# A change to a kernel

A Trainium2 kernel in raw Bass. Each change is traced through the code before it is run; then its result is given, and at the end why.

## The inputs

From the reference program:

~~~python
kernel_name = 'mk_gnn_ffn_d1_gnn_r8_42f988'
_drawn_inputs = setup_inputs
def setup_inputs(seed: int=0):
    np.random.seed(seed)
    _w = jnp.asarray
    def _rec_inputs():
        import jax
        import jax.numpy as jnp
        _gk = jax.random.key(seed)
        x = -0.0006008 + 1.001 * jax.random.normal(jax.random.fold_in(_gk, 1), (6250, 256), jnp.float32)
        src = jax.random.randint(jax.random.fold_in(_gk, 2), (100000,), 0, 6250, jnp.int32)
        dst = jax.random.randint(jax.random.fold_in(_gk, 3), (100000,), 0, 6250, jnp.int32)
        _o = jnp.argsort(dst, stable=True)
        src = src[_o]
        dst = dst[_o]
        return (x, src, dst)
    x, src, dst = _rec_inputs()
    def _L0_gnn_setup():
        import jax, jax.numpy as jnp
        import numpy as np
        N_NODES = 1250
        key = jax.random.key(seed)
        k1, k2, k3, k4 = jax.random.split(key, 4)
        h = jax.random.normal(k1, (N_NODES, 256), dtype=jnp.float32)
        edge_index = jax.random.randint(k2, (2, 40000), 0, N_NODES, dtype=jnp.int64)
        W = jax.random.normal(k3, (256, 512), dtype=jnp.float32) * (1.0 / np.sqrt(512.0))
        b = jax.random.normal(k4, (256,), dtype=jnp.float32) * 0.01
        return {'h': h, 'edge_index': edge_index, 'W': W, 'b': b}
    _L0_gnn_all = _L0_gnn_setup()
    _L0_gnn_in = {k: v for k, v in _L0_gnn_all.items() if k in ('W', 'b')}
    del _L0_gnn_all
    def _L0_ffn_setup():
        import jax, jax.numpy as jnp
        import numpy as np
        E = 8
        K = 2
        D = 256
        H = 512
        DOUT = 256
        EPS = 1e-05
        key = jax.random.key(seed)
        ks = jax.random.split(key, 9)
        s = 0.02
        return {'x': jax.random.normal(ks[0], (4, 1024, D), jnp.float32), 'gamma': 1.0 + 0.05 * jax.random.normal(ks[1], (D,), jnp.float32), 'beta': 0.05 * jax.random.normal(ks[2], (D,), jnp.float32), 'Wr': 0.01 * jax.random.normal(ks[3], (D, E), jnp.float32), 'br': jnp.zeros((E,), jnp.float32), 'W1': s * jax.random.normal(ks[4], (E, D, H), jnp.float32), 'b1': s * jax.random.normal(ks[5], (E, H), jnp.float32), 'W2': s * jax.random.normal(ks[6], (E, H, DOUT), jnp.float32), 'b2': s * jax.random.normal(ks[7], (E, DOUT), jnp.float32)}
    _L0_ffn_all = _L0_ffn_setup()
    _L0_ffn_in = {k: v for k, v in _L0_ffn_all.items() if k in ('gamma', 'beta', 'Wr', 'br', 'W1', 'b1', 'W2', 'b2')}
    del _L0_ffn_all
    return {'x': x, 'src': src, 'dst': dst, 'L0_gnn_W': _L0_gnn_in['W'], 'L0_gnn_b': _L0_gnn_in['b'], 'L0_ffn_gamma': _L0_ffn_in['gamma'], 'L0_ffn_beta': _L0_ffn_in['beta'], 'L0_ffn_Wr': _L0_ffn_in['Wr'], 'L0_ffn_br': _L0_ffn_in['br'], 'L0_ffn_W1': _L0_ffn_in['W1'], 'L0_ffn_b1': _L0_ffn_in['b1'], 'L0_ffn_W2': _L0_ffn_in['W2'], 'L0_ffn_b2': _L0_ffn_in['b2']}
def setup_inputs(seed=0):
    import zlib
    import numpy as np
    out = dict(_drawn_inputs(seed))
    spreads = {'L0_ffn_br': (0.0, 0.1)}
    factors = {'L0_gnn_b': 7.441,
     'L0_ffn_gamma': 7.443,
     'L0_ffn_beta': 6.444,
     'L0_ffn_b1': 8.0,
     'L0_ffn_b2': 5.237}
    for name, (base, spread) in spreads.items():
        noise = np.random.default_rng([zlib.crc32(name.encode()), seed]).standard_normal(out[name].shape)
        drawn = base * np.exp(spread * noise) if base else spread * noise
        out[name] = jnp.asarray(drawn.astype(out[name].dtype))
    for name, factor in factors.items():
        out[name] = (out[name] * factor).astype(out[name].dtype)
    return out
~~~

## The kernel

This version passes the check below. Parts that the changes do not touch are left out, as marked.

~~~python
from contextlib import ExitStack
import concourse.bass as bass
from concourse import mybir
F32 = mybir.dt.float32
BF16 = mybir.dt.bfloat16
I32 = mybir.dt.int32
U32 = mybir.dt.uint32
ALU = mybir.AluOpType
ACT = mybir.ActivationFunctionType
AX_X = mybir.AxisListType.X
ds = bass.ds
P = 128
CREDIT = 16
EPS = 1e-5
class Event:
    def __init__(self, nc, name, per=1, credit_by=None):
        self.sem = nc.alloc_semaphore(name)
        self.per, self.done, self.credit = per, 0, 0
        if credit_by is not None:
            self.credit = per
            credit_by.sem_inc(self.sem, per)
    def inc(self, instruction):
        instruction.then_inc(self.sem, 1)
        self.done += 1
        return self.done
    def wait(self, engine, n=None, round=0, back=0, apart=False):
        n = self.per if n is None else n
        value = round * self.per + (n + self.credit - back * self.per)
        if apart and not isinstance(round, int):
            value = engine.to_reg(value)
            engine.wait_ge(self.sem, 1)
        engine.wait_ge(self.sem, value)
class Chain(Event):
    def begin(self, round=0):
        self.done, self.round = 0, round
    def then(self, engine, instruction, apart=False):
        n = self.inc(instruction)
        self.wait(engine, n, self.round, apart=apart)
        return n
    def end(self):
        assert self.done == self.per, (self.done, self.per)
def build(nc, x, src, dst, gnn_w, gnn_b, gamma, beta, wr, br, w1, b1, w2, b2, out):
    pe, dve, act, pool, sp = nc.tensor, nc.vector, nc.scalar, nc.gpsimd, nc.sync
    N, D = x.shape
    (E,) = src.shape
    X, _, H = w1.shape
    DO = w2.shape[2]
    DC = D // P
    HC = H // P
    NT = -(-N // P)
    ET = -(-E // P)
    TAIL = N - (NT - 1) * P
    B = 7
    NB = NT // B
    assert NT == B * NB and NB % 2 == 1 and D == 256 and DO == D and H == 512 and X == 8
    SPR = 17
    STEPS = SPR * NT
    assert STEPS >= ET + NT - 1
    HALF = 9
    SB = STEPS // B
    assert SB * B == STEPS and SB <= P
    TABLE = STEPS - NT + 1
    FIRSTS = ET - 1
    ROW = D + 4
    QUEUE = (NT + 1) * P
    IDLE = X * QUEUE
    TRASH = IDLE + P
    QROWS = TRASH + 2 * P
    QUEUE_TILES = (2 * N + X * (P - 1)) // P
    PAIRS = -(-QUEUE_TILES // 2)
    QT = 2 * PAIRS + 4
    OUT_ROWS = out.shape[0]
    assert OUT_ROWS >= N + P and OUT_ROWS >= NT * P
    def sb(name, shape, dt=F32):
        return nc.alloc_sbuf_tensor(name, shape, dt)
    g_rows = nc.dram_tensor("g_rows", (NT * P, D), F32).ap()
    src_tab = nc.dram_tensor("src_tab", (TABLE * P,), I32).ap()
    dst_tab = nc.dram_tensor("dst_tab", (TABLE * P,), I32).ap()
    b1_new = nc.dram_tensor("b1_new", (X, H), F32).ap()
    queue = nc.dram_tensor("queue", (QROWS, ROW), F32).ap()
    w1_sb = sb("w1_sb", [P, X, DC, H])
    region = sb("region", [P, X * HC * DO])
    xall = sb("xall", [P, NT, D])
    GW = D + 1
    acc = sb("acc", [P, NT * GW])
    acc3 = acc[:, :].rearrange("p (t c) -> p t c", t=NT)
    pay = sb("pay", [P, 2, B, ROW])
    pairbuf = sb("pairbuf", [P, 4, D])
    rowsb, trsb = pairbuf[:, 0:2, :], pairbuf[:, 2:4, :]
    wgt = sb("wgt", [P, 2 * DC, D])
    ident = sb("ident", [P, P])
    ones = sb("ones", [P, P])
    tri_b = sb("tri_b", [P, P], BF16)
    ones_b = sb("ones_b", [P, P], BF16)
    iota = sb("iota", [P, P])
    pcol = sb("pcol", [P, 1])
    pcol_i = sb("pcol_i", [P, 1], I32)
    gb_row = sb("gb_row", [1, D])
    n_row = sb("n_row", [1, STEPS], I32)
    mv = sb("mv", [P, B, 2])
    rstd = sb("rstd", [P, NT])
    nmr = sb("nmr", [P, NT])
    b1_col = sb("b1_col", [P, X * HC])
    b1_sb = sb("b1_sb", [X * HC, P])
    stats = sb("stats", [P, B, 6])
    sd = sb("sd", [P, B])
    idx_a = sb("idx_a", [P, HALF], I32)
    idx_b = sb("idx_b", [P, SPR - HALF], I32)
    wr_sb = sb("wr_sb", [P, DC, X])
    br_row = sb("br_row", [1, X])
    gam = sb("gam", [P, DC])
    bet = sb("bet", [P, DC])
    def at(base, offset, *shape):
        n = 1
        for s in shape:
            n *= s
        v = base[:, offset:offset + n]
        if len(shape) == 2:
            v = v.rearrange("p (a b) -> p a b", a=shape[0])
        return v, offset + n
    pay_flat = pay[:, :, :, :].rearrange("p a b c -> p (a b c)")
    fst_i, o = at(region, 0, FIRSTS)
# ... lines 123 to 128 left out
    RELW = STEPS + SPR
    assert o <= X * HC * DO - RELW
    rel, _ = at(region, X * HC * DO - RELW, RELW)
    grow, o = at(region, 0, SPR, GW)
    hot_a, o = at(region, o, HALF, P)
    hot_b, o = at(region, o, SPR - HALF, P)
    assert o <= X * HC * DO - RELW
    w2_sb = region[:, :].rearrange("p (e k o) -> p e k o", e=X, k=HC)
    iota_i, o = at(pay_flat, 0, STEPS)
    iota_f, o = at(pay_flat, o, STEPS)
# ... lines 139 to 142 left out
    pad_i = pairbuf[:, 0:4, :].rearrange("p a b -> p (a b)")[0:1, 0:8 * P].rearrange("p (a b) -> p a b", a=2).bitcast(I32)
    w1_flat = w1_sb[:, :, :, :].rearrange("p e c h -> p (e c h)")
    stage = [at(w1_flat, k * B * D, B, D)[0] for k in range(2)]
    LATE = -(-2 * B * D // (DC * H))
    psum = [nc.alloc_psum_tensor(f"psum{n}", [P, 512], F32) for n in range(8)]
    def sem(name):
        return nc.alloc_semaphore(name)
    c_dve = Chain(nc, "c_dve")
    c_dve.begin()
    c_dve.per = 0
    c_pool = Chain(nc, "c_pool")
    c_pool.begin()
    c_pool.per = 0
    c_pe = Chain(nc, "c_pe")
    c_pe.begin()
    c_pe.per = 0
    c_act = Chain(nc, "c_act")
    c_act.begin()
    c_act.per = 0
    s_edges, s_fst, s_small, s_gw, s_w1 = (sem(n) for n in ("s_edges", "s_fst", "s_small", "s_gw", "s_w1"))
    act.dma_start(src_tab[0:E], src[:]).then_inc(s_edges, 16)
    act.dma_start(dst_tab[0:E], dst[:]).then_inc(s_edges, 16)
    act.dma_start(fst_i[0:1, :], dst[P:E:P].unsqueeze(0), allow_slow_non_contiguous=True).then_inc(s_fst, 16)
    act.dma_start(wg_sb[:, :, :], gnn_w.rearrange("(o p) i -> p o i", p=P)).then_inc(s_gw, 16)
    act.dma_start(gb_row[:, :], gnn_b.unsqueeze(0)).then_inc(s_small, 16)
    act.dma_start(gam[:, :], gamma.rearrange("(c p) -> p c", p=P), allow_slow_non_contiguous=True).then_inc(s_small, 16)
    act.dma_start(bet[:, :], beta.rearrange("(c p) -> p c", p=P), allow_slow_non_contiguous=True).then_inc(s_small, 16)
    act.dma_start(wr_sb[:, :, :], wr.rearrange("(c p) e -> p c e", p=P)).then_inc(s_small, 16)
    act.dma_start(br_row[:, :], br.unsqueeze(0)).then_inc(s_small, 16)
    act.dma_start(b1_sb[:, :], b1.rearrange("e (k p) -> (e k) p", p=P)).then_inc(s_small, 16)
    pool.iota(iota_i, [[1, STEPS]], channel_multiplier=0)
    t_iota = c_pool.inc(pool.iota(pcol_i[:, :], [[0, 1]], channel_multiplier=1))
    step_i = sb("step_i", [P, B], I32)
    t_step = c_pool.inc(pool.iota(step_i[:, :], [[SB, B]], channel_multiplier=1))
    t_zeros = c_pool.inc(pool.memset(acc[:, :], 0.0))
    PADN = TABLE * P - E
    dve.memset(pad_i[:, 0, :], 0)
    t_pad = c_dve.inc(dve.memset(pad_i[:, 1, :], 2 * NT * P))
    c_dve.wait(sp, t_pad)
    sp.dma_start(src_tab[E:E + PADN].unsqueeze(0), pad_i[:, 0, 0:PADN]).then_inc(s_edges, 16)
    sp.dma_start(dst_tab[E:E + PADN].unsqueeze(0), pad_i[:, 1, 0:PADN]).then_inc(s_edges, 16)
    t_tail = c_dve.inc(dve.memset(xall[96:P, NT - 1, :], 0.0))
    dve.memset(ones[:, :], 1.0)
    dve.memset(ones_b[:, :], 1.0)
# ... lines 187 to 189 left out
    c_dve.then(dve, dve.tensor_copy(pcol[:, :], pcol_i[:, :]))
    dve.tensor_scalar(ident[:, :], iota[:, :], pcol[:, 0:1], None, ALU.is_equal)
    bound = sb("bound", [P, 1])
    dve.tensor_scalar(bound[:, :], pcol[:, :], float(P), float(P), ALU.mult, ALU.add)
    t_const = c_dve.inc(dve.tensor_scalar(tri_b[:, :], iota[:, :], pcol[:, 0:1], None, ALU.is_gt))
    s_x, s_tail = [sem("s_x0"), sem("s_x1")], sem("s_tail")
    for b in range(NB):
        if b == 1:
            c_dve.wait(sp, t_tail)
            sp.dma_start(xall[0:TAIL, NT - 1, :], x[(NT - 1) * P:N, :]).then_inc(s_tail, 16)
        if b >= 2:
            sp.wait_ge(s_x[b % 2], 16 * (b // 2))
        t0, t1 = b * B, min((b + 1) * B, NT - 1)
        sp.dma_start(xall[:, t0:t1, :], x[t0 * P:t1 * P, :].rearrange("(t p) d -> p t d", p=P)).then_inc(s_x[b % 2], 16)
    for e in range(LATE, X):
        sp.dma_start(w1_sb[:, e, :, :], w1[e].rearrange("(c p) h -> p c h", p=P)).then_inc(s_w1, 16)
    c_dve.wait(pe, t_const)
    pe.wait_ge(s_gw, 16)
    for c in range(2 * DC):
        for o_ in range(2):
            i = pe.transpose(psum[4 + c // 2][:, (c % 2) * D + o_ * P:(c % 2) * D + (o_ + 1) * P],
                             wg_sb[:, o_, c * P:(c + 1) * P], ident[:, :])
    t = c_pe.inc(i)
    c_pe.wait(dve, t)
    for g in range(DC):
        i = dve.tensor_copy(wgt[:, 2 * g:2 * g + 2, :].rearrange("p a b -> p (a b)"), psum[4 + g][:, :])
    t_wgt = c_dve.inc(i)
    dve.wait_ge(s_fst, 16)
    t_fst = c_dve.inc(dve.tensor_copy(fst_f[0:1, :], fst_i[0:1, :]))
    c_dve.wait(pe, t_fst)
    pe.matmul(psum[0][0:NT, 0:512], ones[0:1, 0:NT], fst_f[0:1, 0:512], start=True, stop=True)
    t = c_pe.inc(pe.matmul(psum[1][0:NT, 0:FIRSTS - 512], ones[0:1, 0:NT], fst_f[0:1, 512:FIRSTS], start=True, stop=True))
    c_pe.wait(dve, t)
    c_dve.wait(dve, t_const)
    dve.tensor_scalar(below[0:NT, 0:512], psum[0][0:NT, 0:512], bound[0:NT, 0:1], None, ALU.is_lt)
    c_dve.then(dve, dve.tensor_scalar(below[0:NT, 512:FIRSTS], psum[1][0:NT, 0:FIRSTS - 512], bound[0:NT, 0:1], None, ALU.is_lt))
    key = sb("key", [P, 1])
    c_dve.then(dve, dve.tensor_reduce(key[0:NT, :], below[0:NT, :], AX_X, ALU.add))
    c_dve.then(dve, dve.tensor_tensor(key[0:NT, :], key[0:NT, :], pcol[0:NT, :], ALU.add))
    t = c_dve.inc(dve.tensor_scalar(passed[0:NT, :], iota_f[0:NT, :], key[0:NT, 0:1], None, ALU.is_gt))
    c_dve.wait(pe, t)
    pe.matmul(psum[0][0:1, 0:512], ones[0:NT, 0:1], passed[0:NT, 0:512], start=True, stop=True)
    pe.matmul(psum[1][0:1, 0:STEPS - 512], ones[0:NT, 0:1], passed[0:NT, 512:STEPS], start=True, stop=True)
    for b in range(B):
        m = pe.matmul(psum[2][0:SB, b:b + 1], passed[0:NT, b * SB:(b + 1) * SB], ones[0:NT, 0:1], start=True, stop=True)
    t = c_pe.inc(m)
    c_pe.wait(dve, t)
    last = float(NT - 1)
    dve.tensor_scalar(n_row[0:1, 0:512], psum[0][0:1, 0:512], last, None, ALU.min)
    t_nrow = c_dve.inc(dve.tensor_scalar(n_row[0:1, 512:STEPS], psum[1][0:1, 0:STEPS - 512], last, None, ALU.min))
    n_col, step_col, e_col, e_idx = sb("n_col", [P, B]), sb("step_col", [P, B]), sb("e_col", [P, B]), sb("e_idx", [P, B], I32)
    c_pool.wait(dve, t_step)
    dve.tensor_copy(step_col[:, :], step_i[:, :])
    c_dve.then(dve, dve.tensor_scalar(n_col[0:SB, :], psum[2][0:SB, 0:B], last, None, ALU.min))
    c_dve.then(dve, dve.tensor_tensor(e_col[0:SB, :], step_col[0:SB, :], n_col[0:SB, :], ALU.subtract))
    t = c_dve.inc(dve.tensor_copy(e_idx[0:SB, :], e_col[0:SB, :]))
    t_ncol = c_dve.inc(dve.tensor_scalar(n_col[0:SB, :], n_col[0:SB, :], float(P), None, ALU.mult))
    c_dve.wait(pool, t)
    pool.wait_ge(s_edges, 64)
    s_tab = sem("s_tab")
    for k, tab in enumerate((src_tab, dst_tab)):
        tiles = tab.rearrange("(a b) -> a b", b=P)
        for b in range(B):
            pool.indirect_dma_start(tab_i[0:SB, k * B + b, :], None, tiles,
                                    bass.IndirectOffsetOnAxis(e_idx[0:SB, b:b + 1], 0)).then_inc(s_tab, 16)
    pool.wait_ge(s_tab, 16 * 2 * B)
    c_dve.wait(pool, t_ncol)
    c_pool.then(pool, pool.tensor_copy(tab_f[0:SB, :, :], tab_i[0:SB, :, :]))
    t_tabf = c_pool.inc(pool.tensor_tensor(tab_f[0:SB, B:2 * B, :], tab_f[0:SB, B:2 * B, :],
                                           n_col[0:SB, :].unsqueeze(2).broadcast_to([SB, B, P]), ALU.subtract))
    s_g = [sem("s_g0"), sem("s_g1")]
    ln = Chain(nc, "ln_dve", per=5)
    ln_sd = Event(nc, "ln_sd")
    n_h = Event(nc, "n_h", B)
    n_tr = Event(nc, "n_tr", B)
    n_cp = Event(nc, "n_cp", B)
    n_mm = Event(nc, "n_mm", B)
    n_g = Event(nc, "n_g", B)
    for k in range(2):
        act.sem_inc(s_g[k], CREDIT)
    def tile_stats(b, j):
        return dve.bn_stats(stats[:, j, :], xall[:, ds(b * B + j, 1), :].rearrange("p a d -> p (a d)"))
    def scales(b, stats_done):
        ln.begin(b)
        ln.then(dve, stats_done, apart=True)
        for j in range(B):
            i = dve.bn_aggr(mv[:, j, :], stats[:, j, :])
        ln.then(dve, i)
        t = ln.inc(dve.tensor_scalar(sd[:, :], mv[:, :, 1], EPS, None, ALU.add))
        ln.wait(act, t, b)
        ln_sd.inc(act.activation(sd[:, :], sd[:, :], ACT.Sqrt))
        ln_sd.wait(dve, 1, b)
        r = rstd[:, ds(b * B, B)]
        ln.then(dve, dve.reciprocal(r, sd[:, :]))
        ln.inc(dve.scalar_tensor_tensor(nmr[:, ds(b * B, B)], mv[:, :, 0], -1.0, r, ALU.mult, ALU.mult))
        ln.end()
    def norm(b, par, landed, staged):
        ln.wait(act, None, b)
        for j in range(B + 2):
            if j < B:
                if j >= 2:
                    n_tr.wait(act, j - 1, b)
                n_h.inc(act.activation(rowsb[:, j % 2, :], xall[:, ds(b * B + j, 1), :].rearrange("p a d -> p (a d)"), ACT.Identity,
                                       bias=nmr[:, ds(b * B + j, 1)], scale=rstd[:, ds(b * B + j, 1)]))
                n_h.wait(pe, j + 1, b)
                if j >= 2:
                    n_cp.wait(pe, j - 1, b)
                for c in range(DC):
                    i = pe.transpose(psum[j % 2][:, c * P:(c + 1) * P], rowsb[:, j % 2, c * P:(c + 1) * P], ident[:, :])
                n_tr.inc(i)
                n_tr.wait(dve, j + 1, b)
                if j >= 2:
                    n_mm.wait(dve, j - 1, b)
                n_cp.inc(dve.tensor_copy(trsb[:, j % 2, :], psum[j % 2][:, 0:D]))
            if landed is not None:
                if j == 0:
                    dve.wait_ge(s_x[1 - par], landed)
                if j < (B + 1) // 2:
                    for q in range(2 * j, min(2 * j + 2, B)):
                        last_stats = tile_stats(b + 1, q)
                elif j == (B + 1) // 2:
                    scales(b + 1, last_stats)
            if 1 <= j <= B:
                q = j - 1
                n_cp.wait(pe, q + 1, b)
                if q >= 2:
                    n_g.wait(pe, q - 1, b)
                for c in range(DC):
                    i = pe.matmul(psum[2 + q % 2][:, 0:D], trsb[:, q % 2, c * P:(c + 1) * P], wgt[:, DC + c, :],
                                  start=(c == 0), stop=(c == DC - 1))
                n_mm.inc(i)
            if j >= 2:
                q = j - 2
                if q == 0:
                    act.wait_ge(s_g[par], staged)
                n_mm.wait(act, q + 1, b)
                n_g.inc(act.copy(stage[par][:, q, :], psum[2 + q % 2][:, 0:D]))
        n_g.wait(act, B, b)
        act.dma_start(g_rows[ds(b * (B * P), B * P), :].rearrange("(t p) d -> p t d", p=P), stage[par]).then_inc(s_g[par], 16)
    dve.wait_ge(s_tail, 16)
    dve.wait_ge(s_x[0], 16)
    for j in range(B):
        i = tile_stats(0, j)
    scales(0, i)
    c_dve.wait(pe, t_wgt)
    dve.wait_ge(s_edges, 64)
    act.wait_ge(s_edges, 64)
    with nc.Fori(0, NB // 2) as r:
        norm(r * 2, 0, r * 16 + 16, r * 16 + CREDIT)
        norm(r * 2 + 1, 1, r * 16 + 32, r * 16 + CREDIT)
    c_pool.wait(pe, t_tabf)
    groups = [(0, 4), (4, B)]
    for k in range(2):
        for g, (lo, hi) in enumerate(groups):
            for b in range(lo, hi):
                i = pe.transpose(psum[4 + 2 * k + g][:, (b - lo) * SB:(b - lo + 1) * SB], tab_f[0:SB, k * B + b, :], ident[0:SB, 0:SB])
    t = c_pe.inc(i)
    norm(NB - 1, 0, None, 16 * (NB // 2) + CREDIT)
    c_pe.wait(dve, t)
    dve.memset(rel[:, STEPS:RELW], -1.0)
    dve.memset(srcs[:, STEPS:RELW], 0)
    for g, (lo, hi) in enumerate(groups):
        dve.tensor_copy(srcs[:, lo * SB:hi * SB], psum[4 + g][:, 0:(hi - lo) * SB])
        i = dve.tensor_copy(rel[:, lo * SB:hi * SB], psum[6 + g][:, 0:(hi - lo) * SB])
    t_rel = c_dve.inc(i)
    step_mm = Event(nc, "step_mm", SPR, credit_by=pe)
    step_add = Event(nc, "step_add", SPR, credit_by=dve)
# ... lines 357 to 364 left out
    own_add = Event(nc, "own_add", credit_by=dve)
    got = [sem(f"got{k}") for k in range(SPR)]
    BANKS = 4
    def one_hot(out_t, first, n):
        return dve.tensor_tensor(out_t, iota[:, :].unsqueeze(1).broadcast_to([P, n, P]),
                                 rel[:, ds(first, n)].unsqueeze(2).broadcast_to([P, n, P]), ALU.is_equal)
    c_dve.wait(dve, t_rel)
    t_ones = c_dve.inc(dve.memset(grow[:, :, D:GW], 1.0))
# ... lines 373 to 375 left out
    c_dve.wait(act, t_rel)
    idx_a_up.inc(act.copy(idx_a[:, :], srcs[:, 0:HALF]))
    idx_b_up.inc(act.copy(idx_b[:, :], srcs[:, HALF:SPR]))
    c_dve.wait(pe, t_ones)
    c_dve.wait(pool, t_rel)
    pool.wait_ge(s_g[0], 16 * (NB // 2 + 1) + CREDIT)
    pool.wait_ge(s_g[1], 16 * (NB // 2) + CREDIT)
    sp.wait_ge(s_g[0], 16 * (NB // 2 + 1) + CREDIT)
    sp.wait_ge(s_g[1], 16 * (NB // 2) + CREDIT)
    s_w1_late = sem("s_w1_late")
    for e in range(LATE):
        sp.dma_start(w1_sb[:, e, :, :], w1[e].rearrange("(c p) h -> p c h", p=P)).then_inc(s_w1_late, 16)
    pe.wait_ge(s_w1, 16 * (X - LATE))
    pe.wait_ge(s_small, 16 * 6)
    act.wait_ge(s_small, 16 * 6)
    dve.wait_ge(s_small, 16 * 6)
    for c in range(DC):
        pe.matmul(psum[6][0:1, 0:X], bet[:, c:c + 1], wr_sb[:, c, :], start=(c == 0), stop=False)
    pe.matmul(psum[6][0:1, 0:X], ones[0:1, 0:1], br_row[0:1, :], start=False, stop=True)
    for e in [*range(LATE, X), *range(LATE)]:
        if e == 0:
            pe.wait_ge(s_w1_late, 16 * LATE)
        for k in range(HC):
            for c in range(DC):
                i = pe.matmul(psum[7][:, e * HC + k:e * HC + k + 1], w1_sb[:, e, c, k * P:(k + 1) * P], bet[:, c:c + 1],
                              start=(c == 0), stop=(c == DC - 1))
    t = c_pe.inc(i)
    c_pe.wait(act, t)
    t_col = c_act.inc(act.copy(b1_col[:, :], psum[7][:, 0:X * HC]))
    c_act.wait(pe, t_col)
    t_b1 = c_pe.inc(pe.transpose(psum[6][0:X * HC, P:2 * P], b1_col[:, :], ident[:, :]))
    c_pe.wait(dve, t_b1)
    dve.tensor_copy(br_row[0:1, :], psum[6][0:1, 0:X])
    for c in range(DC):
        dve.tensor_scalar(wr_sb[:, c, :], wr_sb[:, c, :], gam[:, c:c + 1], None, ALU.mult)
    t_b1 = c_dve.inc(dve.tensor_tensor(b1_sb[:, :], b1_sb[:, :], psum[6][0:X * HC, P:2 * P], ALU.add))
    for e in range(X):
        for c in range(DC):
            i = act.mul(w1_sb[:, e, c, :], w1_sb[:, e, c, :], gam[:, c:c + 1])
    t_w1 = c_act.inc(i)
    s_b1 = sem("s_b1")
    c_dve.wait(sp, t_b1)
    sp.dma_start(b1_new.rearrange("e (k p) -> (e k) p", p=P), b1_sb[:, :]).then_inc(s_b1, 16)
    with nc.Fori(0, NT) as r:
        first = r * SPR
        hot_a_free, hot_b_free = HALF, SPR
        step_mm.wait(dve, hot_b_free, r, back=1)
        hot_b_up.inc(one_hot(hot_b, first + HALF, SPR - HALF))
        own_h.inc(act.activation(rowsb[:, 0, :], xall[:, ds(r, 1), :].rearrange("p a d -> p (a d)"), ACT.Identity,
                                 bias=nmr[:, ds(r, 1)], scale=rstd[:, ds(r, 1)]))
        for k in range(SPR):
            if k in (0, HALF):
                (idx_a_up if k < HALF else idx_b_up).wait(pool, 1, r)
            step_mm.wait(pool, k + 1, r, back=1, apart=True)
            idx = idx_a[:, k:k + 1] if k < HALF else idx_b[:, k - HALF:k - HALF + 1]
            pool.indirect_dma_start(grow[:, k, 0:D], None, g_rows, bass.IndirectOffsetOnAxis(idx, 0)).then_inc(got[k], 16)
            bank = psum[k % BANKS]
            pe.wait_ge(got[k], r * 16 + 16)
# ... lines 434 to 441 left out
            hot = hot_a[:, k, :] if k < HALF else hot_b[:, k - HALF, :]
            step_mm.inc(pe.matmul(bank[:, 0:GW], hot, grow[:, k, :], start=True, stop=True))
            window = dve.value_load(n_row[0:1, ds(first + k, 1)], min_val=0, max_val=NT - 1)
            sums = acc3[:, ds(window, 1), :].rearrange("p a c -> p (a c)")
# ... lines 446 to 525 left out
    BUFS = 3
# ... lines 527 to 541 left out
    SCATTERS = 16 * 2 * B
    ch = Chain(nc, "router_dve", per=18)
    def features(b, buf):
        g_st.begin(b)
        tile = lambda v, j: v[:, ds(b * B + j, 1), :].rearrange("p a d -> p (a d)")
# ... lines 547 to 550 left out
        g_st.wait(sp, t, b)
        sp.dma_start(out[ds(b * (B * P), B * P), :].rearrange("(t p) d -> p t d", p=P), xall[:, ds(b * B, B), :]).then_inc(s_out, 16)
        for j in range(B):
            i = dve.bn_stats(stats[:, j, :], tile(xall, j))
        g_st.then(dve, i, apart=True)
# ... lines 556 to 563 left out
        g_xh.wait(dve, 1, b, back=1)
# ... lines 565 to 569 left out
        g_sent.wait(act, 1, b, back=BUFS)
        for j in range(B):
            i = act.activation(payload[buf][:, j, 0:D], tile(xall, j), ACT.Identity, bias=nm[:, j:j + 1], scale=rr[:, j:j + 1])
        g_xh.inc(i)
    def logits(b, buf):
        g_xh.wait(pe, 1, b)
        for j in range(B + 1):
# ... lines 577 to 586 left out
            if j >= 1:
# ... lines 588 to 592 left out
                g_lg.inc(pe.matmul(cols, ones[0:1, :], br_row[0:1, :], start=False, stop=True))
    def route(b, buf):
        ch.begin(b)
        g_lg.wait(dve, B, b)
# ... lines 597 to 599 left out
        ch.then(dve, i, apart=True)
# ... lines 601 to 624 left out
        ch.then(dve, dve.tensor_tensor(wb, ex, wa, ALU.mult), apart=True)
# ... lines 626 to 638 left out
        ch.wait(pool, t, b)
        g_xh.wait(pool, 1, b, apart=True)
        for j in range(B):
            for s in range(2):
# ... lines 643 to 646 left out
        ch.end()
    c_dve.wait(pe, t_b1)
    g_sent.credit = BUFS
    sp.sem_inc(g_sent.sem, BUFS)
# ... lines 651 to 664 left out
    xt, hid, gel, ysb = [None] * 2, [None] * 2, [None] * 2, [None] * 2
    for p_ in range(2):
        qrow[p_], o = at(acc, o, ROW)
        xt[p_], o = at(acc, o, D)
# ... lines 669 to 674 left out
    begin, o = at(acc, o, QT)
# ... lines 676 to 684 left out
    pslot_i = sb("pslot_i", [P, X], I32)
    g_xt.wait(sp, B, NB - 1)
    s_b2 = sem("s_b2")
    sp.wait_ge(s_b1, 16)
    sp.dma_start(b1_bc, b1_new.unsqueeze(0).broadcast_to([P, X, H])).then_inc(s_b2, 16)
    sp.dma_start(b2_bc, b2.unsqueeze(0).broadcast_to([P, X, DO])).then_inc(s_b2, 16)
    c3 = Chain(nc, "c3")
    c3.begin()
# ... lines 693 to 716 left out
    c3.then(dve, dve.scalar_tensor_tensor(off_i, eq_, float(QUEUE), begin, ALU.mult, ALU.add))
    t_tab = c3.then(dve, dve.tensor_scalar(ew_i, eq_, float(X - 1), None, ALU.min))
    c3.wait(sp, t_tab)
    c3.wait(pe, t_tab)
# ... lines 721 to 723 left out
    for k in range(BUFS):
        sp.wait_ge(s_sc[k], SCATTERS * len(range(k, NB, BUFS)))
    f_tx = Event(nc, "f_tx")
    f_xt = Event(nc, "f_xt")
    f_m1 = Event(nc, "f_m1")
    f_hb = Event(nc, "f_hb")
# ... lines 730 to 734 left out
    f_sa = Event(nc, "f_sa", credit_by=pool)
    f_sa.credit = 2
    pool.sem_inc(f_sa.sem, 1)
    s_ld = [sem("s_ld0"), sem("s_ld1")]
    s_add = sem("s_add")
    w_chain = Chain(nc, "w_chain")
    y_chain = Chain(nc, "y_chain")
    tok_idx = sb("tok_idx", [P, 2], I32)
    XT, HID, HT, Y = (0, 1), (2, 3), (4, 5), (6, 7)
    def load_rows(j, par):
        row = sp.value_load(off_i[0:1, ds(j, 1)], min_val=0, max_val=IDLE)
        sp.dma_start(qrow[par], queue[ds(row, P), :]).then_inc(s_ld[par], 16)
    def rows_t(j, par, loads):
        pe.wait_ge(s_ld[par], loads)
        for c in range(DC):
            i = pe.transpose(psum[XT[par]][:, c * P:(c + 1) * P], qrow[par][:, c * P:(c + 1) * P], ident[:, :])
        f_tx.inc(i)
        f_tx.wait(dve, 1, j)
        f_xt.inc(dve.tensor_copy(xt[par], psum[XT[par]][:, 0:D]))
    def weights(j, par, loads):
        dve.wait_ge(s_ld[par], loads)
        dve.tensor_copy(tokens[:, ds(j, 1)], qrow[par][:, D:D + 1])
        w_chain.begin(j)
        w_chain.then(dve, dve.tensor_scalar(wcol[:, ds(j, 1)], qrow[par][:, D + 1:D + 2], eq_[:, ds(j, 1)],
                                            qrow[par][:, D + 2:D + 3], ALU.is_equal, ALU.mult))
        f_w.inc(dve.tensor_scalar(wcol[:, ds(j, 1)], wcol[:, ds(j, 1)], qrow[par][:, D + 3:D + 4], None, ALU.add))
    def layer1(j, par):
        expert = pe.value_load(ew_i[0:1, ds(j, 1)], min_val=0, max_val=X - 1)
        f_xt.wait(pe, 1, j)
        for c in range(DC):
            i = pe.matmul(psum[HID[par]][:, :], xt[par][:, c * P:(c + 1) * P],
                          w1_sb[:, ds(expert, 1), c, :].rearrange("p a h -> p (a h)"), start=(c == 0), stop=(c == DC - 1))
        f_m1.inc(i)
    def bias1(j, par):
        expert = dve.value_load(ew_i[0:1, ds(j, 1)], min_val=0, max_val=X - 1)
        f_m1.wait(dve, 1, j)
        f_hb.inc(dve.tensor_tensor(hid[par], psum[HID[par]][:, :],
                                   b1_bc[:, ds(expert, 1), :].rearrange("p a h -> p (a h)"), ALU.add))
    def next_load(j, par, after):
        f_w.wait(sp, 1, after)
        f_tx.wait(sp, 1, after, apart=True)
        load_rows(j, par)
    load_rows(0, 0)
    load_rows(1, 1)
    g_xt.wait(pe, B, NB - 1)
    g_rk.wait(pe, 1, NB - 1)
    ch.wait(pe, None, NB - 1)
    dve.wait_ge(s_b2, 32)
    for j in range(2):
        rows_t(j, j, 16)
        weights(j, j, 16)
        next_load(j + 2, j, j)
    c_act.wait(pe, t_w1)
    layer1(0, 0)
    bias1(0, 0)
    pe.wait_ge(s_w2, 16 * X)
    pool.wait_ge(s_out, 16 * (NB + 1))
    with nc.Fori(0, PAIRS) as r:
        for par in range(2):
            j = r * 2 + par
            f_hb.wait(pe, 1, j)
            for k in range(HC):
                i = pe.transpose(psum[HT[par]][:, k * P:(k + 1) * P], hid[par][:, k * P:(k + 1) * P], ident[:, :])
            f_th.inc(i)
            f_th.wait(act, 1, j)
# ... lines 800 to 804 left out
            f_ge.wait(pe, 1, j)
            for k in range(HC):
                i = pe.matmul(psum[Y[par]][:, 0:DO], gel[par][:, k * P:(k + 1) * P],
                              w2_sb[:, ds(expert_p, 1), k, :].rearrange("p a o -> p (a o)"), start=(k == 0), stop=(k == HC - 1))
            f_m2.inc(i)
            weights(j + 2, par, r * 16 + 32)
# ... lines 811 to 813 left out
            f_m2.wait(dve, 1, j)
            y_chain.begin(j)
            y_chain.then(dve, dve.tensor_tensor(ysb[par], psum[Y[par]][:, 0:DO],
                                                b2_bc[:, ds(expert_v, 1), :].rearrange("p a o -> p (a o)"), ALU.add))
            dve.tensor_copy(tok_idx[:, par:par + 1], tokens[:, ds(j, 1)])
            f_ys.inc(dve.tensor_scalar(ysb[par], ysb[par], wcol[:, ds(j, 1)], None, ALU.mult))
            f_ys.wait(pool, 1, j, apart=True)
            pool.indirect_dma_start(out, bass.IndirectOffsetOnAxis(tok_idx[:, par:par + 1], 0), ysb[par], None,
                                    compute_op=ALU.add).then_inc(s_add, 16)
# ... lines 823 to 826 left out
    sp.wait_ge(s_add, 16 * 2 * PAIRS)
    sp.wait_ge(s_out, 16 * (NB + 1))
_INS = ['x', 'src', 'dst', 'L0_gnn_W', 'L0_gnn_b', 'L0_ffn_gamma', 'L0_ffn_beta', 'L0_ffn_Wr', 'L0_ffn_br',
        'L0_ffn_W1', 'L0_ffn_b1', 'L0_ffn_W2', 'L0_ffn_b2']
def kernel(**inputs):
# ... lines 832 to 837 left out
    for name in _INS:
        a = _np.ascontiguousarray(inputs[name])
        arrays[f"in_{name}_dram"] = a
        args.append(nc.dram_tensor(f"in_{name}_dram", a.shape, _mybir.dt.from_np(a.dtype), kind="ExternalInput").ap())
    n, d = inputs['x'].shape
    rows = (-(-n // P) + 1) * P
    args.append(nc.dram_tensor("out_dram", (rows, d), _mybir.dt.float32, kind="ExternalOutput").ap())
# ... lines 845 to 848 left out
~~~

## The check

Each version is built for the chip and then run in the instruction-level simulator with its race detector on. The run must end, and the outputs must be finite and agree with the reference within bounds. A version can fail by a data race, a semaphore race, a deadlock, NaN or inf, wrong values, a read of memory that it has not written, or a refusal by the build. The simulator fills memory that was never written with NaN and refuses most reads of bytes that still belong to an earlier tile.

## Change 1, to the kernel above

~~~diff
--- before.py
+++ after.py
@@ -100,8 +100,8 @@
     mv = sb("mv", [P, B, 2])
     rstd = sb("rstd", [P, NT])
     nmr = sb("nmr", [P, NT])
-    b1_col = sb("b1_col", [P, X * HC])
-    b1_sb = sb("b1_sb", [X * HC, P])
+    beta_at = sb("beta_at", [P, DC, X * X])
+    b1_sb = sb("b1_sb", [X, H])
     stats = sb("stats", [P, B, 6])
     sd = sb("sd", [P, B])
     idx_a = sb("idx_a", [P, HALF], I32)
@@ -156,9 +156,6 @@
     c_pe = Chain(nc, "c_pe")
     c_pe.begin()
     c_pe.per = 0
-    c_act = Chain(nc, "c_act")
-    c_act.begin()
-    c_act.per = 0
     s_edges, s_fst, s_small, s_gw, s_w1 = (sem(n) for n in ("s_edges", "s_fst", "s_small", "s_gw", "s_w1"))
     act.dma_start(src_tab[0:E], src[:]).then_inc(s_edges, 16)
     act.dma_start(dst_tab[0:E], dst[:]).then_inc(s_edges, 16)
@@ -169,7 +166,7 @@
     act.dma_start(bet[:, :], beta.rearrange("(c p) -> p c", p=P), allow_slow_non_contiguous=True).then_inc(s_small, 16)
     act.dma_start(wr_sb[:, :, :], wr.rearrange("(c p) e -> p c e", p=P)).then_inc(s_small, 16)
     act.dma_start(br_row[:, :], br.unsqueeze(0)).then_inc(s_small, 16)
-    act.dma_start(b1_sb[:, :], b1.rearrange("e (k p) -> (e k) p", p=P)).then_inc(s_small, 16)
+    act.dma_start(b1_sb[:, :], b1).then_inc(s_small, 16)
     pool.iota(iota_i, [[1, STEPS]], channel_multiplier=0)
     t_iota = c_pool.inc(pool.iota(pcol_i[:, :], [[0, 1]], channel_multiplier=1))
     step_i = sb("step_i", [P, B], I32)
@@ -214,6 +211,24 @@
     for g in range(DC):
         i = dve.tensor_copy(wgt[:, 2 * g:2 * g + 2, :].rearrange("p a b -> p (a b)"), psum[4 + g][:, :])
     t_wgt = c_dve.inc(i)
+    ln = Chain(nc, "ln_dve", per=5)
+    ln_sd = Event(nc, "ln_sd")
+    def tile_stats(b, j):
+        return dve.bn_stats(stats[:, j, :], xall[:, ds(b * B + j, 1), :].rearrange("p a d -> p (a d)"))
+    def scales(b, stats_done):
+        ln.begin(b)
+        ln.then(dve, stats_done, apart=True)
+        for j in range(B):
+            i = dve.bn_aggr(mv[:, j, :], stats[:, j, :])
+        ln.then(dve, i)
+        t = ln.inc(dve.tensor_scalar(sd[:, :], mv[:, :, 1], EPS, None, ALU.add))
+        ln.wait(act, t, b)
+        ln_sd.inc(act.activation(sd[:, :], sd[:, :], ACT.Sqrt))
+        ln_sd.wait(dve, 1, b)
+        r = rstd[:, ds(b * B, B)]
+        ln.then(dve, dve.reciprocal(r, sd[:, :]))
+        ln.inc(dve.scalar_tensor_tensor(nmr[:, ds(b * B, B)], mv[:, :, 0], -1.0, r, ALU.mult, ALU.mult))
+        ln.end()
     dve.wait_ge(s_fst, 16)
     t_fst = c_dve.inc(dve.tensor_copy(fst_f[0:1, :], fst_i[0:1, :]))
     c_dve.wait(pe, t_fst)
@@ -227,6 +242,11 @@
     c_dve.then(dve, dve.tensor_reduce(key[0:NT, :], below[0:NT, :], AX_X, ALU.add))
     c_dve.then(dve, dve.tensor_tensor(key[0:NT, :], key[0:NT, :], pcol[0:NT, :], ALU.add))
     t = c_dve.inc(dve.tensor_scalar(passed[0:NT, :], iota_f[0:NT, :], key[0:NT, 0:1], None, ALU.is_gt))
+    dve.wait_ge(s_tail, 16)
+    dve.wait_ge(s_x[0], 16)
+    for j in range(B):
+        i = tile_stats(0, j)
+    scales(0, i)
     c_dve.wait(pe, t)
     pe.matmul(psum[0][0:1, 0:512], ones[0:NT, 0:1], passed[0:NT, 0:512], start=True, stop=True)
     pe.matmul(psum[1][0:1, 0:STEPS - 512], ones[0:NT, 0:1], passed[0:NT, 512:STEPS], start=True, stop=True)
@@ -258,85 +278,71 @@
     t_tabf = c_pool.inc(pool.tensor_tensor(tab_f[0:SB, B:2 * B, :], tab_f[0:SB, B:2 * B, :],
                                            n_col[0:SB, :].unsqueeze(2).broadcast_to([SB, B, P]), ALU.subtract))
     s_g = [sem("s_g0"), sem("s_g1")]
-    ln = Chain(nc, "ln_dve", per=5)
-    ln_sd = Event(nc, "ln_sd")
-    n_h = Event(nc, "n_h", B)
-    n_tr = Event(nc, "n_tr", B)
-    n_cp = Event(nc, "n_cp", B)
-    n_mm = Event(nc, "n_mm", B)
-    n_g = Event(nc, "n_g", B)
+    n_h = Event(nc, "n_h", 2 * B)
+    n_tr = Event(nc, "n_tr", 2 * B)
+    n_cp = Event(nc, "n_cp", 2 * B)
+    n_mm = Event(nc, "n_mm", 2 * B)
+    n_g = Event(nc, "n_g", 2 * B)
+    for ev, eng in ((n_cp, dve), (n_mm, pe), (n_g, act)):
+        ev.credit = 2
+        eng.sem_inc(ev.sem, 2)
     for k in range(2):
         act.sem_inc(s_g[k], CREDIT)
-    def tile_stats(b, j):
-        return dve.bn_stats(stats[:, j, :], xall[:, ds(b * B + j, 1), :].rearrange("p a d -> p (a d)"))
-    def scales(b, stats_done):
-        ln.begin(b)
-        ln.then(dve, stats_done, apart=True)
+    def tile_h(r, s, t):
+        if t >= 2:
+            n_tr.wait(act, s - 1, r)
+        n_h.inc(act.activation(rowsb[:, s % 2, :], xall[:, ds(r * (2 * B) + s, 1), :].rearrange("p a d -> p (a d)"), ACT.Identity,
+                               bias=nmr[:, ds(r * (2 * B) + s, 1)], scale=rstd[:, ds(r * (2 * B) + s, 1)]))
+    def tile_transpose(r, s):
+        n_h.wait(pe, s + 1, r)
+        n_cp.wait(pe, s - 1, r)
+        for c in range(DC):
+            i = pe.transpose(psum[s % 2][:, c * P:(c + 1) * P], rowsb[:, s % 2, c * P:(c + 1) * P], ident[:, :])
+        n_tr.inc(i)
+        n_tr.wait(dve, s + 1, r)
+        n_mm.wait(dve, s - 1, r)
+        n_cp.inc(dve.tensor_copy(trsb[:, s % 2, :], psum[s % 2][:, 0:D]))
+    def tile_product(r, s):
+        n_cp.wait(pe, s + 1, r)
+        n_g.wait(pe, s - 1, r)
+        for c in range(DC):
+            i = pe.matmul(psum[2 + s % 2][:, 0:D], trsb[:, s % 2, c * P:(c + 1) * P], wgt[:, DC + c, :],
+                          start=(c == 0), stop=(c == DC - 1))
+        n_mm.inc(i)
+    def norm(r, half, last=False):
+        b = r * 2 + half
         for j in range(B):
-            i = dve.bn_aggr(mv[:, j, :], stats[:, j, :])
-        ln.then(dve, i)
-        t = ln.inc(dve.tensor_scalar(sd[:, :], mv[:, :, 1], EPS, None, ALU.add))
-        ln.wait(act, t, b)
-        ln_sd.inc(act.activation(sd[:, :], sd[:, :], ACT.Sqrt))
-        ln_sd.wait(dve, 1, b)
-        r = rstd[:, ds(b * B, B)]
-        ln.then(dve, dve.reciprocal(r, sd[:, :]))
-        ln.inc(dve.scalar_tensor_tensor(nmr[:, ds(b * B, B)], mv[:, :, 0], -1.0, r, ALU.mult, ALU.mult))
-        ln.end()
-    def norm(b, par, landed, staged):
-        ln.wait(act, None, b)
-        for j in range(B + 2):
-            if j < B:
-                if j >= 2:
-                    n_tr.wait(act, j - 1, b)
-                n_h.inc(act.activation(rowsb[:, j % 2, :], xall[:, ds(b * B + j, 1), :].rearrange("p a d -> p (a d)"), ACT.Identity,
-                                       bias=nmr[:, ds(b * B + j, 1)], scale=rstd[:, ds(b * B + j, 1)]))
-                n_h.wait(pe, j + 1, b)
-                if j >= 2:
-                    n_cp.wait(pe, j - 1, b)
-                for c in range(DC):
-                    i = pe.transpose(psum[j % 2][:, c * P:(c + 1) * P], rowsb[:, j % 2, c * P:(c + 1) * P], ident[:, :])
-                n_tr.inc(i)
-                n_tr.wait(dve, j + 1, b)
-                if j >= 2:
-                    n_mm.wait(dve, j - 1, b)
-                n_cp.inc(dve.tensor_copy(trsb[:, j % 2, :], psum[j % 2][:, 0:D]))
-            if landed is not None:
+            s = half * B + j
+            if not last or j + 2 < B:
+                tile_h(r, s + 2, 2)
+            if not last or j + 1 < B:
+                tile_transpose(r, s + 1)
+            tile_product(r, s)
+            if not last:
                 if j == 0:
-                    dve.wait_ge(s_x[1 - par], landed)
-                if j < (B + 1) // 2:
-                    for q in range(2 * j, min(2 * j + 2, B)):
-                        last_stats = tile_stats(b + 1, q)
-                elif j == (B + 1) // 2:
+                    dve.wait_ge(s_x[1 - half], r * 16 + 16 * (half + 1))
+                for q in range(3 * j, min(3 * j + 3, B)):
+                    last_stats = tile_stats(b + 1, q)
+                if j == 3:
                     scales(b + 1, last_stats)
-            if 1 <= j <= B:
-                q = j - 1
-                n_cp.wait(pe, q + 1, b)
-                if q >= 2:
-                    n_g.wait(pe, q - 1, b)
-                for c in range(DC):
-                    i = pe.matmul(psum[2 + q % 2][:, 0:D], trsb[:, q % 2, c * P:(c + 1) * P], wgt[:, DC + c, :],
-                                  start=(c == 0), stop=(c == DC - 1))
-                n_mm.inc(i)
-            if j >= 2:
-                q = j - 2
-                if q == 0:
-                    act.wait_ge(s_g[par], staged)
-                n_mm.wait(act, q + 1, b)
-                n_g.inc(act.copy(stage[par][:, q, :], psum[2 + q % 2][:, 0:D]))
-        n_g.wait(act, B, b)
-        act.dma_start(g_rows[ds(b * (B * P), B * P), :].rearrange("(t p) d -> p t d", p=P), stage[par]).then_inc(s_g[par], 16)
-    dve.wait_ge(s_tail, 16)
-    dve.wait_ge(s_x[0], 16)
-    for j in range(B):
-        i = tile_stats(0, j)
-    scales(0, i)
+                if j == B - 3:
+                    ln.wait(act, None, b + 1)
+            if j == 0:
+                act.wait_ge(s_g[half], r * 16 + CREDIT)
+            n_mm.wait(act, s + 1, r)
+            n_g.inc(act.copy(stage[half][:, j, :], psum[2 + s % 2][:, 0:D]))
+        n_g.wait(act, s + 1, r)
+        act.dma_start(g_rows[ds(b * (B * P), B * P), :].rearrange("(t p) d -> p t d", p=P), stage[half]).then_inc(s_g[half], 16)
     c_dve.wait(pe, t_wgt)
     dve.wait_ge(s_edges, 64)
     act.wait_ge(s_edges, 64)
+    ln.wait(act, None, 0)
+    tile_h(0, 0, 0)
+    tile_h(0, 1, 1)
+    tile_transpose(0, 0)
     with nc.Fori(0, NB // 2) as r:
-        norm(r * 2, 0, r * 16 + 16, r * 16 + CREDIT)
-        norm(r * 2 + 1, 1, r * 16 + 32, r * 16 + CREDIT)
+        norm(r, 0)
+        norm(r, 1)
     c_pool.wait(pe, t_tabf)
     groups = [(0, 4), (4, B)]
     for k in range(2):
@@ -344,7 +350,7 @@
             for b in range(lo, hi):
                 i = pe.transpose(psum[4 + 2 * k + g][:, (b - lo) * SB:(b - lo + 1) * SB], tab_f[0:SB, k * B + b, :], ident[0:SB, 0:SB])
     t = c_pe.inc(i)
-    norm(NB - 1, 0, None, 16 * (NB // 2) + CREDIT)
+    norm(NB // 2, 0, last=True)
     c_pe.wait(dve, t)
     dve.memset(rel[:, STEPS:RELW], -1.0)
     dve.memset(srcs[:, STEPS:RELW], 0)
@@ -387,35 +393,30 @@
         sp.dma_start(w1_sb[:, e, :, :], w1[e].rearrange("(c p) h -> p c h", p=P)).then_inc(s_w1_late, 16)
     pe.wait_ge(s_w1, 16 * (X - LATE))
     pe.wait_ge(s_small, 16 * 6)
-    act.wait_ge(s_small, 16 * 6)
     dve.wait_ge(s_small, 16 * 6)
+    dve.memset(beta_at[:, :, :], 0.0)
+    for c in range(DC):
+        i = dve.tensor_copy(beta_at[:, c, 0:X * X:X + 1], bet[:, c:c + 1].broadcast_to([P, X]))
+    t = c_dve.inc(i)
+    c_dve.wait(pe, t)
     for c in range(DC):
         pe.matmul(psum[6][0:1, 0:X], bet[:, c:c + 1], wr_sb[:, c, :], start=(c == 0), stop=False)
     pe.matmul(psum[6][0:1, 0:X], ones[0:1, 0:1], br_row[0:1, :], start=False, stop=True)
     for e in [*range(LATE, X), *range(LATE)]:
         if e == 0:
             pe.wait_ge(s_w1_late, 16 * LATE)
-        for k in range(HC):
-            for c in range(DC):
-                i = pe.matmul(psum[7][:, e * HC + k:e * HC + k + 1], w1_sb[:, e, c, k * P:(k + 1) * P], bet[:, c:c + 1],
-                              start=(c == 0), stop=(c == DC - 1))
+        for c in range(DC):
+            i = pe.matmul(psum[7][0:X, :], beta_at[:, c, e * X:(e + 1) * X], w1_sb[:, e, c, :],
+                          start=(e == LATE and c == 0), stop=(e == LATE - 1 and c == DC - 1))
     t = c_pe.inc(i)
-    c_pe.wait(act, t)
-    t_col = c_act.inc(act.copy(b1_col[:, :], psum[7][:, 0:X * HC]))
-    c_act.wait(pe, t_col)
-    t_b1 = c_pe.inc(pe.transpose(psum[6][0:X * HC, P:2 * P], b1_col[:, :], ident[:, :]))
-    c_pe.wait(dve, t_b1)
+    c_pe.wait(dve, t)
     dve.tensor_copy(br_row[0:1, :], psum[6][0:1, 0:X])
     for c in range(DC):
         dve.tensor_scalar(wr_sb[:, c, :], wr_sb[:, c, :], gam[:, c:c + 1], None, ALU.mult)
-    t_b1 = c_dve.inc(dve.tensor_tensor(b1_sb[:, :], b1_sb[:, :], psum[6][0:X * HC, P:2 * P], ALU.add))
-    for e in range(X):
-        for c in range(DC):
-            i = act.mul(w1_sb[:, e, c, :], w1_sb[:, e, c, :], gam[:, c:c + 1])
-    t_w1 = c_act.inc(i)
+    t_b1 = c_dve.inc(dve.tensor_tensor(b1_sb[:, :], b1_sb[:, :], psum[7][0:X, :], ALU.add))
     s_b1 = sem("s_b1")
     c_dve.wait(sp, t_b1)
-    sp.dma_start(b1_new.rearrange("e (k p) -> (e k) p", p=P), b1_sb[:, :]).then_inc(s_b1, 16)
+    sp.dma_start(b1_new, b1_sb[:, :]).then_inc(s_b1, 16)
     with nc.Fori(0, NT) as r:
         first = r * SPR
         hot_a_free, hot_b_free = HALF, SPR
@@ -750,7 +751,8 @@
             i = pe.transpose(psum[XT[par]][:, c * P:(c + 1) * P], qrow[par][:, c * P:(c + 1) * P], ident[:, :])
         f_tx.inc(i)
         f_tx.wait(dve, 1, j)
-        f_xt.inc(dve.tensor_copy(xt[par], psum[XT[par]][:, 0:D]))
+        f_xt.inc(dve.tensor_tensor(xt[par].rearrange("p (c t) -> p c t", c=DC), psum[XT[par]][:, 0:D].rearrange("p (c t) -> p c t", c=DC),
+                                   gam[:, :].unsqueeze(2).broadcast_to([P, DC, P]), ALU.mult))
     def weights(j, par, loads):
         dve.wait_ge(s_ld[par], loads)
         dve.tensor_copy(tokens[:, ds(j, 1)], qrow[par][:, D:D + 1])
@@ -784,7 +786,6 @@
         rows_t(j, j, 16)
         weights(j, j, 16)
         next_load(j + 2, j, j)
-    c_act.wait(pe, t_w1)
     layer1(0, 0)
     bias1(0, 0)
     pe.wait_ge(s_w2, 16 * X)
~~~

### Trace

1. Hunks in order.
 - `b1_col` goes, `beta_at` [128,2,64] arrives, and `b1_sb` becomes [8,512].
 - `c_act` goes.
 - The `b1` load loses its rearrange.
 - `tile_stats`, `scales`, `ln` and `ln_sd` move up, and the batch 0 call moves ahead of the `passed` matmuls.
 - `norm` is split into `tile_h`, `tile_transpose` and `tile_product`, running across batches, with `per` 14 and credit 2 on `n_cp`, `n_mm`, `n_g` (psum 0-3, `rowsb`, `trsb`, `stage`).
 - beta·W1 is formed in psum[7][0:8, :]; the `w1_sb` scaling is removed.
 - `rows_t` multiplies by `gam`, and `c_act.wait(pe, t_w1)` goes.

2. Sizes: NT=49, B=7, NB=7, STEPS=833, SB=119, LATE=ceil(3584/1024)=4. Added bytes per partition are 512+2048, removed 128+512, so growth is 1920. The large printed buffers and small ones sum to about 199,000 of roughly 212,900 usable bytes. Left-out allocations prevent a total, but nothing printed is near the limit.

3. Moved `scales(0)`: its `t` is local, so the outer `t` from `passed` still feeds `c_dve.wait(pe, t)`. The outer `i` is reassigned before its next use. DVE waits `s_tail` 16 and `s_x[0]` 16. SP issues the tail after `t_tail`, already passed on DVE. ACT has only DMA starts ahead of the Sqrt. SP sends batch 2 on `s_x[0]` only after seeing 16, so no second increment can meet that wait. There is no cycle.

4. Did the move drop an order? Earlier, `ln` of batch 0 came after the DVE reads of psum[0], psum[1] and psum[2] for `n_row` and `n_col`. Now ACT may make `rowsb` earlier, and `tile_transpose(0, 0)` writes psum[0]. Its waits are `n_h` 1 and `n_cp.wait(pe, -1, 0)` = -1+2 = 1. Only `eng.sem_inc(ev.sem, 2)` on DVE can supply that first value. A sequencer increment does not prove that earlier engine work ended, as the Trainium skill's PSUM page warns. But DVE first executes `c_dve.then(... n_col ...)` and `c_dve.then(... e_col ...)`. Those waits need the `n_row` increment and the psum[2] read to have completed, so the credit comes after all three banks were read. The order is restored by the credit rather than by `ln`.

5. Credits as counts, with global tile T=14r+s. `n_cp.wait(pe, s-1, r)` asks T+1, which is credit 2 plus T-1 copies, so copy T-2 is done. `n_mm.wait(dve, s-1, r)` and `n_g.wait(pe, s-1, r)` work out the same way. `n_tr`, without credit, asks T-1 transposes before `rowsb` is reused. 14 is even, so the parity of s is the parity of T. Each credit is issued by the engine that later increments, and the first increment of `n_cp` needs the first transpose. No different increment can meet these waits.

6. Loop trips. Before the loop: h(0), h(1), transpose(0).
 - r=0, half 0, j=0: h(2) waits `n_tr` 1, then transpose(1), product(0).
 - r=1, half 0, j=5: s+2=7 makes tile 21, the first of batch 3.
 - r=2, half 1, j=6: h(43), transpose(42), product(41).
 - The last call r=3 starts with h(44), transpose(43), product(42), ends h at tile 48 and transposes at 48. Every tile occurs once.

7. Are the scales ready? Stats run 0-2, 3-5, 6 at j=0,1,2, and `scales(b + 1, ...)` runs at j=3. `ln.wait(act, None, b + 1)` at j=4 asks 5(b+1)+5, and tile 7 of the next batch is made at j=5. `s_x` values: half 0 asks 16r+16 on `s_x[1]`; half 1 asks 16r+32 on `s_x[0]`, which is 64 at r=2 for batches 0,2,4,6. All match. The first wait inside `scales` asks 5(b+1)+1, covering the previous batch's final read of `mv`.

8. Deadlock at j=3: DVE's copy(s+1) needs transpose(s+1) and product(s-1); transpose(s+1) needs h(s+1), made a trip before. The Sqrt follows h(s+2), which needs only transpose(s). product(s) needs g(s-2). All dependencies go backwards, so nothing cycles.

9. `stage`: `s_g[half]` asks 16r+16, i.e. 64 at r=3 with three earlier DMAs plus credit. `n_g.wait(act, s + 1, r)` completes before each DMA. The `pairbuf` overlay with `pad_i` is protected by the DVE and ACT `s_edges` 64 waits, still ahead of `tile_h(0, 0, 0)` and the first `trsb` copy.

10. `beta_at`: the slice 0:64:9 names 0,9,...,63, eight places. Block e, columns 8e to 8e+7, is nonzero only at its column e. So `psum[7][0:X, :]` accumulates beta·W1[e] into row e alone. `start` falls on e=4,c=0; `stop` on e=3,c=1; psum[6] is another bank. Output is 512 fp32, one bank. `bet` is covered by DVE's `s_small` wait, `beta_at` by `c_dve.wait(pe, t)`, early W1 by `s_w1` and late W1 by `s_w1_late`.

11. Memset followed by strided copy on DVE writes the same bytes with no wait. Is that a race? DVE is strict FIFO and the Trainium skill's Vector page shows stale reads after a write, not reordered writes. No read lies between, and the matmul waits for the later copy. Whether the detector reports an unwaited same-engine overwrite is not shown by the code or the skill; this stays a residual risk.

12. The add into `b1_sb` has one PSUM and one SBUF input, both [8,512]. `c_pe.wait(dve, t)` follows all reads of `br_row` and `wr_sb`. DVE now reads psum[7] where ACT did, and the `c_act.wait(pe, t_col)` fence is gone. The first later PE writer of psum[7] that is printed is the matmul into `psum[Y[par]]` at par 1; parts of the step loop are left out. `hot_b_up`, and the later `c_dve.wait(pe, t_b1)`, follow this read on DVE; the earlier part of the loop cannot be judged.

13. `rows_t`: partition p, chunk c holds feature 128c+p, and `gam[p, c]` is that feature's gain. Unscaled W1 with scaled rows equals the former product. DVE already waited `s_small`; one operand is PSUM, one SBUF; shapes are [128,2,128]. `b1_new` keeps its [8,512] layout. ACT no longer reads `gam` in printed lines, and printed uses of `c_act` and `b1_col` are all removed.

14. Weighing: no certain fault was found. Residual risks are the unwaited memset/copy pair and the unseen bank use in the step loop. The riskiest new access is the first transpose into psum[0], closed by the DVE credit behind the `n_col` and `e_col` waits. The forecast is a pass.

Verdict before the run: it passes the check (chance of passing: 80 in 100).

### Result

The version failed with a data race.

~~~text
RaceCondition: Single-core race (core 0)
WRITE(beta_at) without proper synchronization with prior op WRITE(beta_at) which is DVE instruction #203, but this WRITE is only synchronized with DVE instructions through #200.
Prior Instruction I-1130 : DVE Memset wait:S[s_small]>=96 out=[dt.float32@beta_at_set:[[128, 128], [1, 128]]] mode=Const constant=0 
Current Instruction I-1131 : DVE TensorCopy out=[dt.float32@beta_at_set:[[128, 128], [9, 8]]] in=[dt.float32@bet_set:[[2, 128], [0, 8]]] 
~~~

## Why change 1 failed

Another version passed the same check. Against the failing version:

~~~diff
--- before.py
+++ after.py
@@ -394,7 +394,7 @@
     pe.wait_ge(s_w1, 16 * (X - LATE))
     pe.wait_ge(s_small, 16 * 6)
     dve.wait_ge(s_small, 16 * 6)
-    dve.memset(beta_at[:, :, :], 0.0)
+    c_dve.then(dve, dve.memset(beta_at[:, :, :], 0.0))
     for c in range(DC):
         i = dve.tensor_copy(beta_at[:, c, 0:X * X:X + 1], bet[:, c:c + 1].broadcast_to([P, X]))
     t = c_dve.inc(i)
~~~

The pair is `dve.memset(beta_at[:, :, :], 0.0)`, instruction #203, and the following `dve.tensor_copy(beta_at[:, c, 0:X * X:X + 1], ...)`. The memset writes all 2×64 = 128 fp32 values of each partition. The copy writes 8 of them at step 9: places 0, 9, ..., 63 of chunk c. All 8 lie inside the memset's range. The memset carries no increment and DVE waits for nothing between the two. DVE had waited only as far as its instruction #200, so the completion of #203 is not known when the copy is issued. The message names the first copy, whose printed pattern is `[9, 8]`.

The rule comes from the message: two VectorE instructions that write the same bytes need a completion wait or an explicit drain between them, queue order not being enough.

The repair, `c_dve.then(dve, dve.memset(...))`, increments `c_dve` on the memset and makes DVE wait for that count before either copy. It orders the pair truly.

Whether a chip would be harmed is not settled. The Trainium skill calls the queue strict FIFO on its PSUM page and reports stale reads after unwaited writes on its Vector page, but states nothing on an unwaited overwrite. If the zero landed last, beta·W1 would lose terms; not run.

The trace in hindsight. Step 11 found the exact pair and let it go. It quoted strict FIFO, noted "No read lies between", and left "a residual risk" because the detector's rule was not shown. That took issue order for enough, although the Vector page denies that the DRAIN makes a same-engine read-after-write safe and the programming notes say same-engine waits are often required. The printed code gave the sign: dependent DVE pairs elsewhere are separated by a wait, mostly through the `then` of a chain such as `c_dve` or `ln`, while this overlapping pair has neither an increment nor a wait. Step 14 then named the first transpose into psum[0] the riskiest new access and forecast a pass.

Step 4 holds: it rested the order on the `c_dve.then` waits that DVE executes before the credit increment, which cover the reads of psum[0] to psum[2]. The passing version keeps that code and was not reported there.

To carry over. When a change adds a memset followed by a partial overwrite of the same tile on the same VectorE queue in raw semaphore code, look for a wait that covers the memset, or an explicit drain, before the overwrite; the race detector asks for one even where no read lies between.
